# A change to a kernel

A Trainium2 kernel in raw Bass. Each change is traced through the code before it is run; then its result is given, and at the end why.

## The inputs

From the reference program:

~~~python
kernel_name = 'mk_adj_resnorm_d2_adj_r2_7cbf16'
~~~

The reference program's inputs, by name, type and shape:

~~~text
x: float32 [8192, 128]
adj: int32 [8192, 8192]
L0_gnn_w1: float32 [128, 128]
L0_gnn_w2: float32 [128, 128]
L0_gnn_w3: float32 [128, 128]
L0_gnn_bias: float32 [128]
L1_gnn_W: float32 [128, 128]
L1_gnn_b: float32 [128]
L1_gnn_we1: float32 [128, 1]
L1_gnn_be1: float32 [1]
L1_gnn_we2: float32 [128, 1]
L1_gnn_be2: float32 [1]
~~~

## The kernel

This version passes the check below. Parts that the changes do not touch are left out, as marked.

~~~python
import math
from contextlib import ExitStack
import concourse.bass as bass
from concourse import mybir
F32, BF16, F16 = mybir.dt.float32, mybir.dt.bfloat16, mybir.dt.float16
U8, I8, U16, U32, I32 = mybir.dt.uint8, mybir.dt.int8, mybir.dt.uint16, mybir.dt.uint32, mybir.dt.int32
F8A, F8B, F8C = mybir.dt.float8e4, mybir.dt.float8e5, mybir.dt.float8e3
ALU = mybir.AluOpType
ACT = mybir.ActivationFunctionType
AX = mybir.AxisListType.X
ds = bass.ds
P = 128
D = 128
NS = 8
RB = 8
SR = RB * P
JC = 8
CC = JC * P
GT = 4
GR = GT * P
NCH = 8
K = NS * NCH
# ... lines 23 to 33 left out
START = 5
EARLY = {
    0: [(0, [0]), (1, [0])],
    1: [(2, [0, 1]), (0, [1]), (1, [1]), (3, [0, 1])],
    2: [(4, [0, 1, 2]), (0, [2]), (1, [2]), (5, [0, 1, 2])],
    3: [(6, [0, 1, 2, 3]), (7, [0, 1, 2, 3])],
    4: [(8, [0, 1, 2, 3]), (9, [0, 1, 2, 3])],
# ... lines 41 to 47 stand in the diff
        segs += part
        n = sum(len(c) for _, c in part)
        slots += [NCH * (b + 1) + START + (i * NCH // n if n >= 6 else i) for i in range(n)]
        for g, c in part:
            seen.setdefault(g, set()).update(c)
    for g in LATE:
        segs.append((g, [c for c in range(NS) if c not in seen.get(g, ())]))
    early = len(slots)
    slots += [max(K + START, slots[-1] + 1) + i for i in range(16 * NS - early)]
    return segs, slots
SEGS, SLOTS = plan()
LOWS = len(SEGS) - 2 * NS
NQ = len(SEGS)
# ... lines 61 to 69 stand in the diff
HOME = [k % 4 if k < 28 else (0, 1, 4)[(k - 28) % 3] if k < 54 else k % 2 for k in range(K)]
LAST = [max([p for p in range(k) if HOME[p] == HOME[k]], default=None) for k in range(K)]
FILL = [HOME[:k + 1].count(HOME[k]) for k in range(K)]
ASK = [max(-1 if p is None else p for p in LAST[:k + 1]) for k in range(K)]
# ... lines 74 to 81 stand in the diff
NSLOT = SLOTS[-1] + 1
assert NB == 128
def at(k):
    return [m for m in range(NB) if SLOTS[m] == k]
def fresh(m):
    return SLOTS[m] == NCH * (BATCH[m][1] // 2 + 1) + START
def ended(m):
    return [q for q in range(NQ) if END[q] == m]
def build(nc, x, adj, w1, w2, w3, bias, W, b, we1, be1, we2, be2, out):
    N = x.shape[0]
    JB = N // P
    assert N == NS * SR
    with ExitStack() as ctx:
        def sb(name, shape, dt):
            return ctx.enter_context(nc.sbuf_tensor(name, shape, dt))
        def sem(name):
            return ctx.enter_context(nc.semaphore(name))
# ... lines 99 to 104 stand in the diff
        in_raw = sb("adj_in", [P, 4 * 4 * CC], U8)
        seen = sb("seen", [P, 2 * CC], U16)
        pk = sb("packed", [P, CC], U8)
        pkb = sb("packed_bf16", [P, CC], BF16)
        U0 = sb("edge_masks", [P, 2 * JC * GR], U8)
        UP = sb("pos_masks", [P, 2 * JC * GR], U8)
        GN = sb("neg_masks", [P, 2 * JC * GR], U8)
        xg = sb("x_rows", [P, RB, D], F32)
        yT = sb("y_turned", [P, 2, GR], F32)
        X1 = sb("x1", [P, RB, D], F32)
        e1row = sb("e1_row", [P, 2, GR], F32)
        ac = sb("a_c_rows", [P, 2, GR], F32)
        tab = tab_raw[:, :].rearrange("p (c k j d) -> p c k j d", c=NS, k=4, j=JC)
# ... lines 118 to 124 stand in the diff
        v2, out_sb = [v2_0, v2_1], [ob0, ob1]
        parts = sb("part_in", [P, 2, GR], F32)
        part_in = [parts[:, n, :] for n in range(2)]
        x1_in = [U0[:, 2048 * (n + 2):2048 * (n + 3)].bitcast(F32).rearrange("p (t d) -> p t d", d=D)
                 for n in range(2)]
        w1_sb, W_sb, Wd, WT, idf, onesq, hacc, hsq, sq1, sq2, b_sq = [
            sb(n, [P, D], F32)[:, :] for n in
            ("w1_sb", "W_sb", "W_less", "WT", "idf", "onesq", "h_rows", "h_spread", "we1_spread", "we2_spread", "b_sq")]
# ... lines 133 to 162 left out
        adj_row = in_raw[:, :].bitcast(BF16)
        g_adj = UP[:, 0:4096].bitcast(BF16).rearrange("p (t c) -> p t c", t=GT)
        g_adjT = GN[:, 0:4096].bitcast(BF16).rearrange("p (n c) -> p n c", n=2)
        w_sb = [w1_sb] + [GN[:, 4096 + 512 * n:4096 + 512 * (n + 1)].bitcast(F32) for n in range(2)]
        g_xg, y_tmp = xg[:, 0:GT, :], xg[:, GT:, :]
        yT_sb, v_sb = yT8[:, 0:GT, :], yT8[:, GT:, :]
        x1_sb, x1T_sb = X1[:, 0:GT, :], X1[:, GT:, :]
        prob_T = U0[:, 0:2048].bitcast(F32).rearrange("p (t c) -> p t c", t=GT)
        x1_tile, v_tile, out_tile = [U0[:, 2048 + 512 * n:2048 + 512 * (n + 1)].bitcast(F32) for n in range(3)]
        e2_T = U0[0:JB, 3584:4096].bitcast(F32)
        tile_col = U0[:, 4096:4096 + 32].bitcast(F32)
        stats, mv = st2, mv2
        var, sd, rs = var2, sd2, rs2
        e12 = cols[:, 0:2, :]
        tt, lt = cols[:, 2, :], cols[:, 3, :]
# ... lines 178 to 183 stand in the diff
            n = (t % 2) * (D + 1)
            return ps[:, 2 * (f % 2) + t // 2, n:n + D + 1]
        E0, E1 = ps[:, 6, :], ps[:, 7, :]
        E0t, E1t = [e.rearrange("p (t c) -> p t c", t=GT) for e in (E0, E1)]
        y_high, y_low = ps[:, 4, :], ps[:, 5, :]
        y_high_t, y_low_t = [y.rearrange("p (t c) -> p t c", t=GT) for y in (y_high, y_low)]
        homes = [in_raw[:, 0:8192], in_raw[:, 8192:16384],
                 tab_raw[:, 2 * 4 * JC * D:3 * 4 * JC * D].bitcast(U8),
                 tab_raw[:, 3 * 4 * JC * D:4 * 4 * JC * D].bitcast(U8),
                 E_raw[:, (NS - 1) * JB * P:]]
        gate_bufs = [GN[:, 0:4096], GN[:, 4096:8192],
                     yT[:, :, :].rearrange("p h i -> p (h i)").bitcast(U8)]
        def half(k, h):
            return homes[HOME[k]][:, 4096 * h:4096 * (h + 1)]
        def bits_of(S, c):
            n = (S * JB + c * JC) * P
            return E_raw[:, n:n + CC]
        def sems(*names):
            return [sem(n) for n in names]
# ... lines 203 to 206 left out
        s_adj = [sem(f"adj_in_{n}") for n in range(5)]
        s_seen, s_p1, s_p2, s_pk, s_conv, s_turn, s_evac, s_u0, s_l0 = sems(
            "seen", "packed_4", "packed_2", "packed_1", "packed_converted", "packed_turned", "edges_ready",
            "edge_masks_ready", "layer0_multiplied")
        s_y, s_xg, s_xb, s_o, s_v, s_st, s_mv, s_var, s_sd, s_rs, s_nm, s_x1 = sems(
            "y_ready", "xg_in", "xb_ready", "o_ready", "v_ready", "stats_ready", "mean_ready", "var_ready",
            "sd_ready", "rs_ready", "minus_mean_ready", "x1_ready")
        s_x1st, s_pe, s_er, s_e1c, s_e1T, s_e1Tc, s_e1st, s_bd = sems(
            "x1_stored", "e_products", "e_sums", "e1_ready", "e1_turned", "e1_turned_copied", "e1_stored", "b_d_ready")
# ... lines 216 to 222 stand in the diff
        s_min, s_exp, s_z, s_zs, s_ev, s_pst = sems(
            "exponents_ready", "a_c_ready", "z_scaled", "z_added", "z_ready", "part_stored")
        s_pld = [sem(f"part_in_{n}") for n in range(2)]
        s_x1i = [sem(f"x1_in_{n}") for n in range(2)]
        s_proj, s_zr, s_num, s_rd, s_v2, s_st2, s_mv2, s_var2, s_sd2, s_rs2, s_nm2, s_out = sems(
            "projected", "empty_rows", "numerators", "reciprocals", "v2_ready", "stats2_ready", "mean2_ready",
            "var2_ready", "sd2_ready", "rs2_ready", "minus_mean2_ready", "out_ready")
        s_store = [sem(f"out_stored_{n}") for n in range(2)]
# ... lines 231 to 236 left out
        general = {name: sem("general_" + name) for name in names}
# ... lines 238 to 241 left out
        wide_names = ("e2_turned", "e2_copied", "e2_stored", "e2_row_in", "adj_in", "penalty", "score", "leaky",
                      "masked", "max", "max_negated", "exp", "sum", "turned", "copied", "product", "x1_in", "v",
                      "stats", "mean", "var", "sd", "scale", "out", "stored")
        wd = {name: sem("wide_" + name) for name in wide_names}
        W_ALL = 16 * 9
        def ge(eng, s, value):
            if value > 0:
                eng.wait_ge(s, value)
        def block_rows(a, S):
# ... lines 251 to 258 stand in the diff
        def tails(k):
            return [(S, k - 8 * (S + 1)) for S in range(NS) if 0 <= k - 8 * (S + 1) < 8]
        G, NC2 = N // GR, N // GR
        MASKS = [(1.0, w_sb[0]), (2.0, w_sb[1]), (3.0, w_sb[2])]
        NM = len(MASKS)
        def flagged(e):
            e.wait_ge(s_flag, 1)
# ... lines 266 to 268 left out
        def _(e):
            xt = x.rearrange("(j p) f -> p j f", p=P)
            row = lambda a: a.rearrange("(a n) -> a n", a=1).broadcast_to([P, a.shape[0]])
            def x_piece(v):
                e.dma_start(x_in[:, v * JC:(v + 1) * JC, :], block_rows(x, v)).then_inc(s_x, 16)
            def xg_load(S):
                e.dma_start(xg[:, :, :], block_rows(x, S)).then_inc(s_xg, 16)
            x_piece(0)
            for dst, src in [(w1_sb, w1), (W_sb, W), (biases[:, 0:D], row(bias)),
# ... lines 278 to 280 left out
                e.dma_start(dst, src).then_inc(s_w, 16)
# ... lines 282 to 284 left out
                    e.wait_ge(s_adj[HOME[v - 2]], 32 * FILL[v - 2])
                x_piece(v)
            xg_load(0)
            def tail(S):
                e.wait_ge(s_x1, S + 1)
                e.dma_start(block_rows(x1_dram, S), X1[:, :, :]).then_inc(s_x1st, 16)
                e.wait_ge(s_e1Tc, S + 1)
# ... lines 292 to 297 stand in the diff
                if q >= 2:
                    e.wait_ge(s_gate, END[q - 2] + 1)
                    e.wait_ge(s_min, q - 1)
                e.wait_ge(s_e1st, 16 * (g // 2 + 1))
                e.dma_start(e1row[:, q % 2, :],
                            e1_dram[g // 2:g // 2 + 1, GT * (g % 2):GT * (g % 2 + 1), :]
# ... lines 304 to 307 left out
            def part_load(q):
                if PRIOR[q] is None:
                    return
                n = ADDS.index(q)
# ... lines 312 to 315 left out
            def x1_load(f):
                if f < 2:
                    e.wait_ge(s_l0, 2 * K)
                else:
                    e.wait_ge(s_v2, f - 1)
                e.wait_ge(s_x1st, 16 * (LATE[f] // 2 + 1))
                e.dma_start(x1_in[f % 2], group_rows(x1_dram, LATE[f])).then_inc(s_x1i[f % 2], 16)
# ... lines 323 to 332 stand in the diff
                for n in range(len(EARLY[S])):
                    if n == 0:
                        next_rows(S)
                    else:
                        row_of(q)
                    if q:
# ... lines 339 to 346 stand in the diff
            for f in range(2 * NS):
                part_load(LOWS + f)
                x1_load(f)
                if f + 1 < 2 * NS:
                    row_of(LOWS + f + 1)
                if f:
                    store(f - 1)
            store(2 * NS - 1)
            all_stored(e)
            with flagged(e):
                e.dma_start(h_sb, xt).then_inc(g_x, 16)
                for dst, src in ((w_sb[1], w2), (w_sb[2], w3)):
                    e.dma_start(dst, src).then_inc(g_w, 16)
# ... lines 360 to 362 left out
                def turn_of(g):
                    e.wait_ge(S["x1_ready"], g + 1)
                    e.dma_start(x1_dram[ds(g * GR, GR), :].rearrange("(t p) f -> p t f", p=P), x1_sb)\
# ... lines 366 to 378 left out
                with e.Fori(0, JB) as i:
                    e.wait_ge(wd["stored"], 16 * (i + 1))
                    e.dma_start(x1_tile, x1_dram[ds(i * P, P), :]).then_inc(wd["x1_in"], 16)
# ... lines 382 to 385 left out
        def _(e):
            def load(k, h):
# ... lines 388 to 393 left out
                else:
                    e.wait_ge(s_pk, LAST[k] + 1)
                e.dma_start(half(k, h).bitcast(F8C).rearrange("p (b c) -> p b c", b=GT),
                            block_rows(adj, S)[:, GT * h:GT * (h + 1), c * CC:(c + 1) * CC])\
                    .then_inc(s_adj[HOME[k]], 16)
            def loads(k):
                for n in range(K):
# ... lines 401 to 410 left out
            for k in range(K):
# ... lines 412 to 414 left out
            with flagged(e):
                all_stored(e)
                with e.Fori(0, G) as g:
                    e.wait_ge(general["xg_in"], 16 * (g + 1))
                    e.tensor_tensor(g_xg, g_xg, biases[:, 0:D].unsqueeze(1).broadcast_to([P, GT, D]), ALU.add)\
# ... lines 420 to 429 left out
        def _(e):
# ... lines 431 to 435 left out
            def split_rest(v):
                sl = slice(v * JC, (v + 1) * JC)
                e.wait_ge(s_vh, v + 1)
                e.tensor_tensor(x_in[:, sl, :], x_in[:, sl, :], v_hl[:, 0, sl, :], ALU.subtract).then_inc(s_vr, 1)
            def check_and_pack(k):
# ... lines 441 to 455 left out
                ge(e, s_conv, k)
                e.scalar_tensor_tensor(pk[:, :].bitcast(U32), a[:, w:2 * w], 2, a[:, 0:w],
                                       ALU.logical_shift_left, ALU.bitwise_or).then_inc(s_pk, 1)
            def spread(dst, src, h):
                src = src.bitcast(U16).rearrange("p (j i) -> p j i", j=JC)
                dst = dst.bitcast(U16).rearrange("p (j n i) -> p j n i", j=JC, n=GT)
                for n in range(GT):
                    by = 4 - BIT[4 * h + n]
                    shift = ALU.logical_shift_left if by >= 0 else ALU.logical_shift_right
                    ins = e.tensor_scalar(dst[:, :, n, :], src, abs(by), MASK, shift, ALU.bitwise_and)
                return ins
            def edge_masks(k, h):
                e.wait_ge(s_evac, k + 1)
                ge(e, s_l0, 2 * (k - 1) + h + 1)
                spread(U0[:, 4096 * h:4096 * (h + 1)], bits_of(k // NCH, k % NCH), h).then_inc(s_u0, 1)
            def masks(m):
                q, g, c, _, _ = BATCH[m]
                ge(e, s_bat, m - 1)
# ... lines 474 to 480 left out
                e.tensor_tensor(u, u, n, ALU.bitwise_xor).then_inc(s_pos, 1)
            def x_and_bias(S):
                e.wait_ge(s_xg, 16 * (S + 1))
                e.wait_ge(s_w, W_ALL)
                e.tensor_tensor(xg[:, :, :], xg[:, :, :], biases[:, 0:D].unsqueeze(1).broadcast_to([P, RB, D]),
                                ALU.add).then_inc(s_xb, 1)
# ... lines 487 to 493 stand in the diff
                for t in range(RB):
                    ins = e.bn_stats(st0[:, t, :], xg[:, t, :])
                ins.then_inc(s_st, 1)
                e.wait_ge(s_st, S + 1)
                for t in range(RB):
                    ins = e.bn_aggr(mv0[:, t, :], st0[:, t, :])
                ins.then_inc(s_mv, 1)
                e.wait_ge(s_mv, S + 1)
                e.tensor_scalar(var0[:, :], mv0[:, :, 1], EPS, None, ALU.add).then_inc(s_var, 1)
            def rs_of(S):
# ... lines 504 to 506 left out
                e.scalar_tensor_tensor(nm0[:, :], mv0[:, :, 0], -1.0, rs0[:, :], ALU.mult, ALU.mult).then_inc(s_nm, 1)
            def e_sums(S):
                sl = slice(JC * S, JC * (S + 1))
                e.wait_ge(s_x1, S + 1)
                e.wait_ge(s_setc, 1)
                for n, dst in enumerate((yT8, xg[:, :, :])):
                    e.tensor_tensor(dst, X1[:, :, :], u_b[:, n, :].unsqueeze(1).broadcast_to([P, RB, D]),
                                    ALU.mult).then_inc(s_pe, 1)
# ... lines 515 to 517 left out
                e.reduce_sum(t2[:, sl], xg[:, :, :], AX).then_inc(s_er, 1)
                e.wait_ge(s_setc, 2)
                e.wait_ge(s_e1c, 2 * S + 1)
                e.tensor_scalar(e1c[:, sl], e1c[:, sl], c_sum[:, :], None, ALU.add).then_inc(s_e1c, 1)
                e.wait_ge(s_er, S + 1)
                e.tensor_scalar(t2c[:, sl], t2[:, sl], T2MAX, -T2MAX, ALU.min, ALU.max).then_inc(s_t2c, 1)
            def rows_sum(S):
                e.wait_ge(s_x1, S + 1)
                e.wait_ge(s_const, 3)
                ge(e, s_ha, S)
                e.tensor_reduce(h_part[:, 0:D - 1], X1[:, :, 0:D - 1].rearrange("p t d -> p d t"), AX, ALU.add)\
                    .then_inc(s_hp, 1)
# ... lines 530 to 544 stand in the diff
                    if q - 1 < LOWS:
                        e.wait_ge(s_pst, 16 * q)
                    else:
                        e.wait_ge(s_proj, q - LOWS)
                e.wait_ge(s_row[q % 2], 16 * (q // 2 + 1))
                for n, by in enumerate((1.0 - SLOPE, SLOPE - 1.0)):
                    ins = e.tensor_scalar(ac[:, n, :], e1row[:, q % 2, :], by, 0.0, ALU.mult, ALU.min)
                ins.then_inc(s_min, 1)
            def collect(q):
                e.wait_ge(s_exp, q + 1)
                e.wait_ge(s_bat, END[q] + 1)
                for n in range(2):
                    ins = e.tensor_tensor(ac[:, n, :], z_bank(q, n), ac[:, n, :], ALU.mult)
                ins.then_inc(s_z, 1)
                e.wait_ge(s_z, q + 1)
                if PRIOR[q] is not None:
                    n = ADDS.index(q)
                    e.tensor_tensor(ac[:, 0, :], ac[:, 0, :], ac[:, 1, :], ALU.add).then_inc(s_zs, 1)
                    e.wait_ge(s_zs, n + 1)
                    e.wait_ge(s_pld[n % 2], 16 * (n // 2 + 1))
                    e.tensor_tensor(ac[:, 0, :], ac[:, 0, :], part_in[n % 2], ALU.add).then_inc(s_ev, 1)
                else:
                    e.tensor_tensor(ac[:, 0, :], ac[:, 0, :], ac[:, 1, :], ALU.add).then_inc(s_ev, 1)
            def quotients(f):
                e.wait_ge(s_proj, f + 1)
                if f == 0:
                    e.wait_ge(s_hwc, 1)
                    e.wait_ge(s_lo, NS)
                for h in range(2):
                    den = ps[:, 2 * (f % 2) + h, 0:2 * (D + 1)].rearrange("p (t c) -> p t c", c=D + 1)[:, :, D]
# ... lines 575 to 577 left out
                for t in range(GT):
                    ins = e.scalar_tensor_tensor(num[:, t, :], hsumW[:, :], zr[:, t:t + 1], pr(f, t),
                                                 ALU.mult, ALU.add)
# ... lines 581 to 585 left out
                ge(e, s_out, f - 1)
                for t in range(GT):
                    ins = e.scalar_tensor_tensor(v2[f % 2][:, t, :], num[:, t, 0:D], rd[:, t:t + 1], x1_in[f % 2][:, t, :],
                                                 ALU.mult, ALU.add)
                ins.then_inc(s_v2, 1)
            def statistics2(f):
# ... lines 592 to 600 left out
                e.tensor_scalar(var2[:, :], mv2[:, :, 1], EPS, None, ALU.add).then_inc(s_var2, 1)
            def rs2_of(f):
                e.wait_ge(s_sd2, f + 1)
                ge(e, s_out, f)
                e.reciprocal(rs2[:, :], sd2[:, :]).then_inc(s_rs2, 1)
                e.wait_ge(s_rs2, f + 1)
                e.scalar_tensor_tensor(nm2[:, :], mv2[:, :, 0], -1.0, rs2[:, :], ALU.mult, ALU.mult).then_inc(s_nm2, 1)
            def after(m):
                for q in ended(m - 1):
                    collect(q)
                for q in ended(m - 4):
                    if q >= LOWS:
                        quotients(q - LOWS)
                for q in ended(m - 5):
                    if q >= LOWS:
                        statistics2(q - LOWS)
                for q in ended(m - 7):
                    if q >= LOWS:
                        rs2_of(q - LOWS)
            def weights_spread():
                e.wait_ge(s_w, W_ALL)
                e.wait_ge(s_const, 1)
                e.tensor_scalar(sq1, onesq, we[:, 0:1], None, ALU.mult)
                e.tensor_scalar(sq2, onesq, we[:, 1:2], None, ALU.mult)
                e.tensor_scalar(b_sq, onesq, b_col[:, :], None, ALU.mult).then_inc(s_spread, 1)
                e.tensor_scalar(Wd, W_sb, W_sb[:, D - 1:D], None, ALU.subtract).then_inc(s_less, 1)
                e.wait_ge(s_less, 1)
                e.tensor_copy(Wd[:, D - 1:D], b_col[:, :]).then_inc(s_less, 1)
            def weights_copied():
                e.wait_ge(s_setup, 1)
                e.wait_ge(s_ident, 4)
                e.tensor_copy(WTx[:, 0:D], ps[:, 3, 0:D])
                e.tensor_copy(WTx[:, D:D + 1], idf[:, D - 1:D])
                e.tensor_copy(WT, ps[:, 3, D:2 * D])
                e.tensor_copy(u_b[:, :, :].rearrange("p k d -> p (k d)"), ps[:, 3, 2 * D:4 * D])
                e.tensor_copy(u12[:, :], ps[:, 4, 0:2])
                e.tensor_tensor(c12[:, :], ps[:, 4, 2:4], biases[:, 2 * D:2 * D + 2], ALU.add).then_inc(s_setc, 1)
                e.wait_ge(s_setc, 1)
                e.tensor_tensor(c_sum[:, :], c12[:, 0:1], c12[:, 1:2], ALU.add).then_inc(s_setc, 1)
            def h_sum():
                e.wait_ge(s_hc, 1)
                e.tensor_copy(h_col[:, :], ps[:, 3, 0:1]).then_inc(s_hcc, 1)
                e.wait_ge(s_hcc, 1)
                e.tensor_scalar(hsq, onesq, h_col[:, :], None, ALU.mult).then_inc(s_hsq, 1)
            def h_sum_copied():
                e.wait_ge(s_hw, 1)
                e.tensor_copy(hsumW[:, :], ps[:, 3, 0:D + 1]).then_inc(s_hwc, 1)
            def bounds():
                e.wait_ge(s_seen, K + 1)
                e.tensor_scalar(seen[:, :], seen[:, :], ODD, None, ALU.bitwise_and).then_inc(s_odd, 1)
                e.wait_ge(s_er, NS)
                e.tensor_scalar(t2n, t2, -1.0, None, ALU.mult).then_inc(s_neg2, 1)
# ... lines 653 to 657 left out
                e.reduce_max(top[:, 0:1], seen[:, :], AX).then_inc(s_top, 1)
            def flag_of():
                e.wait_ge(s_all, 1)
                e.tensor_scalar(fl[:, 0:1], tops[:, 0:1], 1.0, None, ALU.is_ge).then_inc(s_flp, 1)
                e.tensor_tensor(fl[:, 1:2], tops[:, 1:2], tops[:, 2:3], ALU.max).then_inc(s_flp, 1)
                e.wait_ge(s_flp, 2)
                e.scalar_tensor_tensor(flag[:, :], fl[:, 1:2], T2MAX, fl[:, 0:1], ALU.is_gt, ALU.max)\
# ... lines 665 to 671 stand in the diff
                        masks(m)
                        after(m)
                if 1 <= k <= NCH:
                    split_rest(k - 1)
                if k < K:
# ... lines 677 to 682 stand in the diff
                for S, off in tails(k):
                    if off == 2:
                        statistics(S)
                    if off == 3:
                        e_sums(S)
                if 1 <= k <= K:
                    edge_masks(k - 1, 1)
# ... lines 690 to 692 left out
                        after(m)
                if k == 2:
                    weights_spread()
                if k == 4:
                    weights_copied()
                for S, off in tails(k):
                    if off == 0:
# ... lines 700 to 712 stand in the diff
                if k == K + 9:
                    h_sum()
                if k == K + 10:
                    h_sum_copied()
                if k == K + 16:
                    bounds()
                if k == K + 18:
# ... lines 720 to 722 left out
            with flagged(e):
# ... lines 724 to 726 left out
                e.tensor_tensor(h_sb, h_sb, g_v[:, :, 0:D], ALU.subtract).then_inc(g_vr, 1)
                def dve_y(n):
                    e.tensor_scalar(y_tmp, y_low_t, 1.0 / LO, None, ALU.mult).then_inc(S["y_half"], 1)
                    e.wait_ge(S["y_half"], n + 1)
                    e.tensor_tensor(yT_sb, y_high_t, y_tmp, ALU.add).then_inc(S["y_ready"], 1)
                def dve_v(n, g, first_product, final_product):
# ... lines 733 to 737 left out
                    e.tensor_tensor(v_sb, E1t, g_xg if first_product else v_sb, ALU.add).then_inc(S["v_ready"], 1)
                    if final_product:
# ... lines 740 to 749 left out
                        e.tensor_scalar(var[:, :], mv[:, :, 1], EPS, None, ALU.add).then_inc(S["var_ready"], 1)
                def dve_x1(g):
# ... lines 752 to 754 left out
                    for t in range(GT):
                        ins = e.tensor_scalar(x1_sb[:, t, :], v_sb[:, t, :], mv[:, t, 0:1], rs[:, t:t + 1],
                                              ALU.subtract, ALU.mult)
                    ins.then_inc(S["x1_ready"], 1)
                def dve_h(g):
                    e.wait_ge(S["h_ready"], g + 1)
                    e.tensor_tensor(h_sb[:, ds(g * GT, GT), :], E0t,
                                    biases[:, D:2 * D].unsqueeze(1).broadcast_to([P, GT, D]), ALU.add)
                def dve_e(g):
                    e.wait_ge(S["e_ready"], g + 1)
                    e.tensor_tensor(e12[:, :, ds(g * GT, GT)], E1[:, 0:2 * GT].rearrange("p (t k) -> p k t", k=2),
                                    c12[:, :].unsqueeze(2).broadcast_to([P, 2, GT]), ALU.add).then_inc(S["e_copied"], 1)
# ... lines 767 to 786 left out
                with e.Fori(0, JB) as i:
                    e.wait_ge(wd["adj_in"], 16 * (i + 1))
                    e.tensor_scalar(adj_row, adj_row, 0.0, NO_EDGE, ALU.is_le, ALU.mult).then_inc(wd["penalty"], 1)
                    e.wait_ge(wd["score"], i + 1)
                    e.scalar_tensor_tensor(score, score, SLOPE, score, ALU.mult, ALU.max)\
# ... lines 792 to 794 left out
                    e.tensor_tensor(score, score, adj_row, ALU.add).then_inc(wd["masked"], 1)
# ... lines 796 to 798 left out
                    e.tensor_scalar(nm, mx, -1.0, None, ALU.mult).then_inc(wd["max_negated"], 1)
# ... lines 800 to 802 left out
                    e.reciprocal(rden, den).then_inc(wd["scale"], 1)
                    e.wait_ge(wd["scale"], 2 * i + 1)
                    e.wait_ge(wd["x1_in"], 16 * (i + 1))
                    e.wait_ge(wd["product"], NC2 * (i + 1))
                    e.scalar_tensor_tensor(v_tile, E1[:, 0:D], rden, x1_tile, ALU.mult, ALU.add).then_inc(wd["v"], 1)
# ... lines 808 to 813 left out
                    e.tensor_scalar(w_var, mv[:, 0, 1:2], EPS, None, ALU.add).then_inc(wd["var"], 1)
                    e.wait_ge(wd["sd"], i + 1)
                    e.reciprocal(w_rs, w_sd).then_inc(wd["scale"], 1)
                    e.wait_ge(wd["scale"], 2 * i + 2)
                    e.tensor_scalar(out_tile, v_tile, mv[:, 0, 0:1], w_rs, ALU.subtract, ALU.mult)\
# ... lines 819 to 821 left out
        def _(e):
            def split_high(v):
                sl = slice(v * JC, (v + 1) * JC)
                e.wait_ge(s_x, 16 * (v + 1))
                e.activation(v_hl[:, 0, sl, :], x_in[:, sl, :], ACT.Copy).then_inc(s_vh, 1)
            def split_low(v):
                sl = slice(v * JC, (v + 1) * JC)
                e.wait_ge(s_vr, v + 1)
                e.activation(v_hl[:, 1, sl, :], x_in[:, sl, :], ACT.Copy, scale=LOW).then_inc(s_vl, 1)
            def convert(k):
                e.wait_ge(s_pk, k + 1)
                ge(e, s_turn, k)
                e.activation(pkb[:, :].rearrange("p (j q) -> p j q", j=JC),
                             pk[:, :].rearrange("p (q j) -> p j q", j=JC), ACT.Copy).then_inc(s_conv, 1)
            def edges_of(k):
# ... lines 837 to 839 left out
                if k >= (NS - 1) * NCH:
                    e.wait_ge(s_pk, GUEST[4] + 1)
                e.activation(bits_of(k // NCH, k % NCH), psT, ACT.Copy).then_inc(s_evac, 1)
            def gates(m):
                q, g, c, _, _ = BATCH[m]
                if HELD[m] is not None:
                    e.wait_ge(s_bat, HELD[m] + 1)
                if GATE[m] == 2:
                    e.wait_ge(s_er, NS)
                e.wait_ge(s_row[q % 2], 16 * (q // 2 + 1))
                e.wait_ge(s_er, max(c, g // 2) + 1)
                for j in range(JC):
                    n = GR * j
                    ins = e.activation(gate_bufs[GATE[m]][:, n:n + GR].bitcast(I8), e1row[:, q % 2, :], ACT.Sign,
                                       bias=t2[:, JC * c + j:JC * c + j + 1])
                ins.then_inc(s_gate, 1)
            def y_of(S):
# ... lines 857 to 862 stand in the diff
                e.activation(sd0[:, :], var0[:, :], ACT.Sqrt).then_inc(s_sd, 1)
# ... lines 864 to 870 stand in the diff
                                       scale=rs0[:, t:t + 1])
                ins.then_inc(s_x1, 1)
            def b_d_of(S):
                sl = slice(JC * S, JC * (S + 1))
                e.wait_ge(s_t2c, S + 1)
                e.activation(bq[:, sl], t2c[:, sl], ACT.Exp, bias=ln_q[:, :]).then_inc(s_bd, 1)
                e.activation(dq[:, sl], t2c[:, sl], ACT.Exp, bias=ln_q[:, :], scale=SLOPE).then_inc(s_bd, 1)
            def e1_spread(S):
                q = FRESH[S]
                ge(e, s_gate, 0 if q < 2 else END[q - 2] + 1)
                ge(e, s_min, q - 1)
                e.wait_ge(s_e1sp, S + 1)
                e.activation(e1row[:, q % 2, :], ps[:, 3, :], ACT.Copy).then_inc(s_row[q % 2], 16)
            def e1_turned(S):
                e.wait_ge(s_e1T, S + 1)
                ge(e, s_e1st, 16 * S)
                e.activation(e1T[:, :], ps[0:RB, 3, 0:P], ACT.Copy).then_inc(s_e1Tc, 1)
# ... lines 888 to 905 stand in the diff
            def sd2_of(f):
                e.wait_ge(s_var2, f + 1)
                e.activation(sd2[:, :], var2[:, :], ACT.Sqrt).then_inc(s_sd2, 1)
            def out_of(f):
                e.wait_ge(s_nm2, f + 1)
                if f >= 2:
                    e.wait_ge(s_store[f % 2], 16 * (f // 2))
                for t in range(GT):
                    ins = e.activation(out_sb[f % 2][:, t, :], v2[f % 2][:, t, :], ACT.Identity, bias=nm2[:, t:t + 1],
                                       scale=rs2[:, t:t + 1])
                ins.then_inc(s_out, 1)
            def after(m):
                for q in ended(m - 1):
                    a_c(q)
                for q in ended(m - 6):
                    if q >= LOWS:
                        sd2_of(q - LOWS)
                for q in ended(m - 8):
                    if q >= LOWS:
                        out_of(q - LOWS)
            e.wait_ge(s_const, 1)
            for k in range(NSLOT):
                for S, off in tails(k):
                    if off == 3:
                        x1_of(S)
                if 1 <= k <= K:
# ... lines 932 to 934 left out
                for S, off in tails(k):
                    if off == 4:
# ... lines 937 to 941 left out
                for S, off in tails(k):
                    if off == 2:
                        sd_of(S)
                if k < K:
                    convert(k)
                if k < NCH:
                    split_high(k)
# ... lines 949 to 958 stand in the diff
                        e1_spread(S)
                for m in at(k + 1):
                    if fresh(m):
                        gates(m)
                    after(m)
            for m in range(NB, NB + AFTER):
                after(m)
            with flagged(e):
# ... lines 967 to 969 left out
                e.activation(g_v[:, :, 0:D], h_sb, ACT.Copy).then_inc(g_vh, 1)
                e.wait_ge(g_vr, 1)
                e.activation(g_v[:, :, D:2 * D], h_sb, ACT.Copy, scale=LO).then_inc(g_vl, 1)
                e.sem_inc(g_evac, 2)
                with e.Fori(0, G) as g:
                    for m in range(NM):
                        with e.Fori(0, NC2) as c:
                            k = (g * NM + m) * NC2 + c
                            for i in range(2):
                                e.wait_ge(g_turn, 2 * k + i + 3)
                                e.activation(g_adjT[:, i, :], ps[:, 2 * i:2 * i + 2, :], ACT.Copy).then_inc(g_evac, 1)
# ... lines 981 to 983 left out
                    e.activation(x1T_sb, E0t, ACT.Copy).then_inc(S["x1T_ready"], 1)
                nm, w_var, w_sd = [tile_col[:, n:n + 1] for n in (1, 4, 5)]
                e.wait_ge(wd["e2_turned"], 2)
                e.activation(e2_T, E0[0:JB, 0:P], ACT.Copy).then_inc(wd["e2_copied"], 1)
                e.wait_ge(wd["e2_row_in"], 16)
                with e.Fori(0, JB) as i:
# ... lines 990 to 993 left out
                    with e.Fori(0, NC2) as c:
                        e.wait_ge(wd["turned"], i * NC2 + c + 1)
                        e.activation(prob_T, E0t, ACT.Copy).then_inc(wd["copied"], 1)
# ... lines 997 to 999 left out
        def _(e):
            def layer0(k, h):
# ... lines 1002 to 1007 left out
                for j in range(JC):
                    n = 4096 * h + GR * j
                    for i, kind in enumerate((F8A, F8B)):
                        ins = e.matmul(ps[:, h, :], v_hl[:, i, JC * c + j, :], U0[:, n:n + GR].bitcast(kind),
                                       start=c == 0 and j == 0 and i == 0,
                                       stop=c == NCH - 1 and j == JC - 1 and i == 1)
                ins.then_inc(s_l0, 1)
            def turn(k):
                e.wait_ge(s_conv, k + 1)
                ge(e, s_evac, k)
                for j in range(JC):
                    ins = e.transpose(psT[:, j * P:(j + 1) * P], pkb[:, j * P:(j + 1) * P], idb[:, :])
                ins.then_inc(s_turn, 1)
# ... lines 1021 to 1033 stand in the diff
                e.wait_ge(s_v, 2 * S + 2)
                e.transpose(ps[0:RB, 3, 0:P], e1c[:, JC * S:JC * (S + 1)], idf).then_inc(s_e1T, 1)
            def e1_spread(S):
                e.wait_ge(s_e1Tc, S + 1)
                for t in range(GT):
                    ins = e.matmul(ps[:, 3, t * P:(t + 1) * P], idf[0:RB, t:t + 1].broadcast_to([RB, P]), e1T[:, :],
                                   start=True, stop=True)
# ... lines 1041 to 1047 stand in the diff
                        e.wait_ge(s_setc, 1)
                e.wait_ge(s_pos, m + 1)
                both = UP[:, 4096 * (m % 2):4096 * (m % 2 + 1)], gate_bufs[GATE[m]]
                for j in range(JC):
                    n = GR * j
                    for k, mask in enumerate(both):
                        for i in range(2):
                            ins = e.matmul(z_bank(q, k), tab[:, c, 2 * k + i, j, :], mask[:, n:n + GR].bitcast(F8A),
                                           start=first and j == 0 and i == 0, stop=final and j == JC - 1 and i == 1)
                ins.then_inc(s_bat, 1)
            def project(f):
                e.wait_ge(s_ev, LOWS + f + 1)
                if f == 0:
                    e.wait_ge(s_y, 2 * NS)
                elif f == 1:
                    e.wait_ge(s_hwc, 1)
                    e.wait_ge(s_v, 2 * NS)
# ... lines 1065 to 1069 left out
            def after(m):
                for q in ended(m - 2):
                    if q >= LOWS:
                        project(q - LOWS)
            def weights():
# ... lines 1075 to 1077 left out
                e.transpose(ps[:, 3, 0:D], Wd, idf)
                e.transpose(ps[:, 3, D:2 * D], W_sb, idf)
                e.matmul(ps[:, 3, 2 * D:3 * D], sq1, W_sb, start=True, stop=True)
                e.matmul(ps[:, 3, 3 * D:4 * D], sq2, W_sb, start=True, stop=True)
                e.matmul(ps[:, 4, 0:2], W_sb, we[:, :], start=True, stop=True)
                e.matmul(ps[:, 4, 2:4], b_sq, we[:, :], start=True, stop=True).then_inc(s_setup, 1)
            def h_sum():
                e.wait_ge(s_ha, NS)
                e.wait_ge(s_e1Tc, NS)
                e.matmul(ps[:, 3, 0:1], hacc, onesq[:, 0:1], start=True, stop=True).then_inc(s_hc, 1)
            def h_sum_rows():
                e.wait_ge(s_hsq, 1)
                e.matmul(ps[:, 3, 0:D + 1], hsq, WTx[:, :], start=True, stop=True).then_inc(s_hw, 1)
            e.wait_ge(s_ident, 4)
            for k in range(NSLOT):
# ... lines 1093 to 1099 stand in the diff
                        e1_spread(S)
                if 2 <= k < K + 2:
                    layer0(k - 2, 1)
                for m in at(k):
                    if not fresh(m):
                        batch(m)
                        after(m)
                if k < K:
                    turn(k)
                for m in at(k):
                    if fresh(m):
                        batch(m)
                        after(m)
# ... lines 1113 to 1118 stand in the diff
                    weights()
                if k == K + 8:
                    h_sum()
                if k == K + 9:
                    h_sum_rows()
            for m in range(NB, NB + AFTER):
                after(m)
            with flagged(e):
# ... lines 1127 to 1131 left out
                def g_chunk(g, m, c, start, stop):
# ... lines 1133 to 1135 left out
                    for i in range(2):
                        for jj in range(2):
                            for t in range(GT):
                                j = 2 * i + jj
                                ins = e.matmul(ps[:, 2 * i + jj, t * P:(t + 1) * P], g_adj[:, t, j * P:(j + 1) * P],
# ... lines 1141 to 1194 left out
def kernel(**inputs):
# ... lines 1196 to 1200 left out
    for name in _INS:
        a = np.ascontiguousarray(inputs[name])
        arrays[name] = a
        args.append(nc.dram_tensor(name, a.shape, mybir.dt.from_np(a.dtype), kind="ExternalInput").ap())
    out = nc.dram_tensor("out", inputs["x"].shape, F32, kind="ExternalOutput").ap()
    build(nc, *args, out)
    return run(nc, [arrays], core_ids=[0]).results[0]["out"]
~~~

## The check

Each version is built for the chip and then run in the instruction-level simulator with its race detector on. The run must end, and the outputs must be finite and agree with the reference within bounds. A version can fail by a data race, a semaphore race, a deadlock, NaN or inf, wrong values, a read of memory that it has not written, or a refusal by the build. The simulator fills memory that was never written with NaN and refuses most reads of bytes that still belong to an earlier tile. The race detector takes semaphore waits and drains, with what follows from them, as order. Queue order serves between TensorE's matmuls and transposes, except in the row-tile case below; on another engine it does not order a compute instruction's write after an earlier compute instruction's read, whatever the distance. It also counts as data races, when nothing orders them, two engines on one PSUM bank and 32-partition quadrant, reads included; two matmuls from different row tiles of one tiling mode into one bank and quadrant; and two Pool instructions in which different Q7 cores both read or both write the same 16 partitions, the cores being counted from each operand's start partition. A wait on an engine's compute instruction covers its earlier compute instructions. Most reads of SBUF or PSUM bytes last written under another tensor's name are refused, padding included.

## Change 1, to the kernel above

~~~diff
--- before.py
+++ after.py
@@ -41,7 +41,7 @@
     5: [(10, [0, 1, 2, 3]), (11, [0, 1, 2, 3])],
     6: [(12, [0, 1, 2, 3]), (13, [0, 1, 2, 3])],
 }
-LATE = [2, 14] + [g for g in range(2 * NS) if g not in (2, 14)]
+LATE = [2, 3, 0, 1] + list(range(4, 2 * NS))
 def plan():
     segs, slots, seen = [], [], {}
     for b, part in EARLY.items():
@@ -61,9 +61,6 @@
 BATCH = [(q, g, c, i == 0, i == len(cols) - 1)
          for q, (g, cols) in enumerate(SEGS) for i, c in enumerate(cols)]
 NB = len(BATCH)
-PAIR = [b for b in BATCH if b[0] in (LOWS, LOWS + 1)]
-N0 = BATCH.index(PAIR[0])
-BATCH[N0:N0 + len(PAIR)] = [b for b in PAIR if b[2] < 4] + [b for b in PAIR if b[2] >= 4]
 END = [max(m for m in range(NB) if BATCH[m][0] == q) for q in range(NQ)]
 PRIOR = [max([p for p in range(q) if SEGS[p][0] == SEGS[q][0]], default=None) for q in range(NQ)]
 ADDS = [q for q in range(NQ) if PRIOR[q] is not None]
@@ -74,8 +71,7 @@
 GUEST = {n: max(k for k in range(K) if HOME[k] == n) for n in (2, 3, 4)}
 FRESH = [sum(len(EARLY[b]) for b in range(S)) for S in range(NS - 1)]
 AFTER = 9
-AGAIN = (4, 5, 6)
-BUILD = {4: K + 3, 5: K + 5, 6: K + 7, 7: K + 9}
+STAGED = (4, 5, 6)
 ROOM = max(m for m in range(NB) if SLOTS[m] <= K + START) + 3
 GATE = [m % 2 if m < ROOM else (2, (ROOM - 2) % 2, (ROOM - 1) % 2)[(m - ROOM) % 3] for m in range(NB)]
 HELD = [max([p for p in range(m) if GATE[p] == GATE[m]], default=None) for m in range(NB)]
@@ -99,6 +95,7 @@
         x1_dram = nc.dram_tensor("x1_scratch", (N, D), F32).ap()
         e1_dram = nc.dram_tensor("e1_scratch", (NS, RB, P), F32).ap()
         e2_dram = nc.dram_tensor("e2_scratch", (JB, P), F32).ap()
+        tab_dram = nc.dram_tensor("table_scratch", (len(STAGED), 2, P, JC * D), F32).ap()
         part_dram = nc.dram_tensor("part_scratch", (2 * NS, P, GR), F32).ap()
         E_raw = sb("edges", [P, NS * JB * P], U8)
         tab_raw = sb("tables", [P, NS * 4 * JC * D], F16)
@@ -118,7 +115,6 @@
         v_hl = tab_raw[:, 4 * 4 * JC * D:].rearrange("p (k j d) -> p k j d", k=2, j=JB)
         x_in = E_raw[:, 4 * JB * P:].bitcast(F32).rearrange("p (j d) -> p j d", d=D)
         yT8 = yT[:, :, :].rearrange("p h (t d) -> p (h t) d", d=D)
-        xr = [in_raw[:, 4096 * n:4096 * (n + 1)].bitcast(F32).rearrange("p (t d) -> p t d", d=D) for n in range(3)]
         num = in_raw[:, 0:4 * GT * (D + 1)].bitcast(F32).rearrange("p (t d) -> p t d", d=D + 1)
         v2_0, v2_1, ob0, ob1 = [in_raw[:, 4096 + 2048 * n:4096 + 2048 * (n + 1)].bitcast(F32)
                                 .rearrange("p (t d) -> p t d", d=D) for n in range(4)]
@@ -178,6 +174,8 @@
         ps = ctx.enter_context(nc.psum_tensor("ps", [P, 8, GR], F32))
         psT = ps[:, 2, :].bitcast(BF16)
         o_bank = ps[:, 3, :].rearrange("p (t c) -> p t c", t=GT)
+        def o_of_bank(S, h):
+            return ps[:, 2, :].rearrange("p (t c) -> p t c", t=GT) if h and S == NS - 1 else o_bank
         def z_bank(q, k):
             return ps[:, 4 + 2 * (q % 2) + k, :]
         def pr(f, t):
@@ -216,7 +214,8 @@
         s_hi, s_lo, s_hp, s_ha = sems("table_high", "tables_ready", "h_part", "h_rows_added")
         s_half, s_e1sp = sems("packed_4_half", "e1_spread")
         s_t2c = sem("t2_bounded")
-        s_xr = [sem(f"x1_again_{n}") for n in range(3)]
+        s_tabst = sem("table_stored")
+        s_tabin = [sem(f"table_in_{n}") for n in STAGED]
         s_row = [sem(f"e1_row_in_{n}") for n in range(2)]
         s_gate, s_unp, s_neg, s_pos, s_bat = sems(
             "gates_ready", "bits_spread", "neg_ready", "pos_ready", "batch_multiplied")
@@ -251,8 +250,11 @@
             return a[S * SR:(S + 1) * SR, :].rearrange("(p t) f -> p t f", t=RB)
         def group_rows(a, g):
             return block_rows(a, g // 2)[:, GT * (g % 2):GT * (g % 2 + 1), :]
-        def table_source(S):
-            return xr[S - 4] if S in AGAIN else X1
+        def table_place(S, k):
+            if S in STAGED:
+                return (yT, xg)[k // 2][:, :, :].rearrange("p a b -> p (a b)").bitcast(F16)\
+                    .rearrange("p (k j d) -> p k j d", k=2, j=JC)[:, k % 2]
+            return tab[:, S, k]
         def all_stored(e):
             for n in range(2):
                 e.wait_ge(s_store[n], 16 * NS)
@@ -292,6 +294,12 @@
                 e.dma_start(e1_dram[S], e1T[:, :]).then_inc(s_e1st, 16)
             def next_rows(S):
                 e.wait_ge(s_er, S + 1)
+                if S in STAGED:
+                    for n in range(2):
+                        e.wait_ge(s_lo, S + 1)
+                        e.dma_start(tab_dram[S - 4, n], (yT, xg)[n][:, :, :].rearrange("p a b -> p (a b)"))\
+                            .then_inc(s_tabst, 16)
+                    e.wait_ge(s_tabst, 16 * (2 * (S - 3)))
                 xg_load(S + 1)
             def row_of(q):
                 g = SEGS[q][0]
@@ -323,10 +331,12 @@
             def store(f):
                 e.wait_ge(s_out, f + 1)
                 e.dma_start(group_rows(out, LATE[f]), out_sb[f % 2]).then_inc(s_store[f % 2], 16)
-            def x1_again(n):
-                e.wait_ge(s_pk, K)
-                e.wait_ge(s_x1st, 16 * (n + 5))
-                e.dma_start(xr[n], block_rows(x1_dram, n + 4)).then_inc(s_xr[n], 16)
+            def table_load(S):
+                e.wait_ge(s_l0, 2 * K)
+                e.wait_ge(s_tabst, 16 * 2 * (S - 3))
+                for n in range(2):
+                    e.dma_start(tab[:, S, 2 * n:2 * n + 2].rearrange("p k j d -> p (k j d)").bitcast(F32),
+                                tab_dram[S - 4, n]).then_inc(s_tabin[S - 4], 16)
             q = 0
             for S in range(NS - 1):
                 tail(S)
@@ -339,8 +349,8 @@
                         part_store(q - 1)
                     part_load(q)
                     q += 1
-            for n in range(3):
-                x1_again(n)
+            for S in STAGED:
+                table_load(S)
             row_of(LOWS)
             tail(NS - 1)
             part_store(LOWS - 1)
@@ -487,7 +497,7 @@
             def v_of(S, h):
                 e.wait_ge(s_xb, S + 1)
                 e.wait_ge(s_o, 2 * S + h + 1)
-                e.tensor_tensor(xg[:, GT * h:GT * (h + 1), :], o_bank, xg[:, GT * h:GT * (h + 1), :], ALU.add)\
+                e.tensor_tensor(xg[:, GT * h:GT * (h + 1), :], o_of_bank(S, h), xg[:, GT * h:GT * (h + 1), :], ALU.add)\
                     .then_inc(s_v, 1)
             def statistics(S):
                 e.wait_ge(s_v, 2 * S + 2)
@@ -530,15 +540,14 @@
                 e.wait_ge(s_hp, S + 1)
                 e.tensor_tensor(hacc[:, 0:D - 1], hacc[:, 0:D - 1], h_part[:, 0:D - 1], ALU.add).then_inc(s_ha, 1)
             def low(S):
-                src = table_source(S)
                 for k, f in ((0, bq), (2, dq)):
+                    hi, lo = table_place(S, k), table_place(S, k + 1)
                     e.wait_ge(s_hi, 2 * S + k // 2 + 1)
                     for t in range(RB):
                         j = JC * S + t
-                        e.scalar_tensor_tensor(tab[:, S, k + 1, t, 0:D - 1], src[:, t, 0:D - 1], f[:, j:j + 1],
-                                               tab[:, S, k, t, 0:D - 1], ALU.mult, ALU.subtract)
-                    ins = e.tensor_tensor(tab[:, S, k + 1, :, D - 1], f[:, JC * S:JC * (S + 1)],
-                                          tab[:, S, k, :, D - 1], ALU.subtract)
+                        e.scalar_tensor_tensor(lo[:, t, 0:D - 1], X1[:, t, 0:D - 1], f[:, j:j + 1],
+                                               hi[:, t, 0:D - 1], ALU.mult, ALU.subtract)
+                    ins = e.tensor_tensor(lo[:, :, D - 1], f[:, JC * S:JC * (S + 1)], hi[:, :, D - 1], ALU.subtract)
                 ins.then_inc(s_lo, 1)
             def exponents(q):
                 if q:
@@ -665,7 +674,7 @@
                     .then_inc(s_flag, 1)
             for k in range(NSLOT):
                 for S, off in tails(k):
-                    if off == 2:
+                    if off == 2 and S < NS - 1:
                         v_of(S, 0)
                 for m in at(k):
                     if not fresh(m):
@@ -677,6 +686,8 @@
                     check_and_pack(k)
                 for S, off in tails(k):
                     if off == 2:
+                        if S == NS - 1:
+                            v_of(S, 0)
                         v_of(S, 1)
                 if 1 <= k <= K:
                     edge_masks(k - 1, 0)
@@ -700,13 +711,10 @@
                         x_and_bias(S)
                     if off == 2:
                         rs_of(S)
-                    if off == 4 + min(S, 1) and S < 4:
+                    if off == 4 + min(S, 1):
                         low(S)
                     if off == 5:
                         rows_sum(S)
-                for S in BUILD:
-                    if k == BUILD[S] + 1:
-                        low(S)
                 for m in at(k):
                     for q in ended(m):
                         exponents(q)
@@ -857,6 +865,8 @@
                 for h in range(2):
                     e.wait_ge(s_l0, 2 * (NCH * S + NCH - 1) + h + 1)
                     ge(e, s_er, S)
+                    if S - 1 in STAGED:
+                        e.wait_ge(s_tabst, 16 * (2 * (S - 4)))
                     e.activation(yT[:, h, :], ps[:, h, :], ACT.Copy, scale=1.0 / HIGH).then_inc(s_y, 1)
             def sd_of(S):
                 e.wait_ge(s_var, S + 1)
@@ -864,7 +874,7 @@
             def x1_of(S):
                 e.wait_ge(s_nm, S + 1)
                 ge(e, s_ha, S)
-                ge(e, s_lo, min(S, 4))
+                ge(e, s_lo, S)
                 ge(e, s_x1st, 16 * S)
                 for t in range(RB):
                     ins = e.activation(X1[:, t, :], xg[:, t, :], ACT.Identity, bias=nm0[:, t:t + 1],
@@ -888,18 +898,15 @@
             def high(S):
                 if S in GUEST:
                     e.wait_ge(s_pk, GUEST[S] + 1)
-                if S in AGAIN:
-                    e.wait_ge(s_xr[S - 4], 16)
-                    e.wait_ge(s_l0, 2 * K)
-                else:
-                    e.wait_ge(s_x1, S + 1)
+                e.wait_ge(s_x1, S + 1)
+                e.wait_ge(s_er, S + 1)
                 e.wait_ge(s_bd, 2 * (S + 1))
-                src = table_source(S)
                 for k, f in ((0, bq), (2, dq)):
+                    hi = table_place(S, k)
                     for t in range(RB):
                         j = JC * S + t
-                        e.activation(tab[:, S, k, t, 0:D - 1], src[:, t, 0:D - 1], ACT.Copy, scale=f[:, j:j + 1])
-                    e.activation(tab[:, S, k, :, D - 1], f[:, JC * S:JC * (S + 1)], ACT.Copy).then_inc(s_hi, 1)
+                        e.activation(hi[:, t, 0:D - 1], X1[:, t, 0:D - 1], ACT.Copy, scale=f[:, j:j + 1])
+                    e.activation(hi[:, :, D - 1], f[:, JC * S:JC * (S + 1)], ACT.Copy).then_inc(s_hi, 1)
             def a_c(q):
                 e.wait_ge(s_min, q + 1)
                 e.activation(ac[:, :, :], ac[:, :, :], ACT.Exp).then_inc(s_exp, 1)
@@ -949,10 +956,7 @@
                 for S, off in tails(k):
                     if off == 1:
                         y_of(S)
-                    if off == 4 and S < 4:
-                        high(S)
-                for S in BUILD:
-                    if k == BUILD[S]:
+                    if off == 4:
                         high(S)
                 for S, off in tails(k):
                     if off == 4 and S < NS - 1:
@@ -1021,13 +1025,15 @@
             def o_of(S, h):
                 e.wait_ge(s_y, 2 * S + h + 1)
                 if h:
-                    e.wait_ge(s_v, 2 * S + 1)
+                    if S < NS - 1:
+                        e.wait_ge(s_v, 2 * S + 1)
                 elif S:
                     e.wait_ge(s_e1Tc, S)
                 else:
                     e.wait_ge(s_setc, 1)
+                bank = o_of_bank(S, h)
                 for t in range(GT):
-                    ins = e.matmul(o_bank[:, t, :], yT[:, h, t * P:(t + 1) * P], w1_sb, start=True, stop=True)
+                    ins = e.matmul(bank[:, t, :], yT[:, h, t * P:(t + 1) * P], w1_sb, start=True, stop=True)
                 ins.then_inc(s_o, 1)
             def e1_turn(S):
                 e.wait_ge(s_e1c, 2 * S + 2)
@@ -1041,7 +1047,10 @@
                 ins.then_inc(s_e1sp, 1)
             def batch(m):
                 q, g, c, first, final = BATCH[m]
-                e.wait_ge(s_lo, c + 1)
+                if c in STAGED:
+                    e.wait_ge(s_tabin[c - 4], 32)
+                else:
+                    e.wait_ge(s_lo, c + 1)
                 if first:
                     ge(e, s_ev, q - 1)
                     if q == 0:
@@ -1093,7 +1102,7 @@
                 if 2 <= k < K + 2:
                     layer0(k - 2, 0)
                 for S, off in tails(k):
-                    if off == 2:
+                    if off == 2 and S < NS - 1:
                         o_of(S, 1)
                 for S, off in tails(k):
                     if off == 4 and S < NS - 1:
@@ -1113,6 +1122,8 @@
                 for S, off in tails(k):
                     if off == 1:
                         o_of(S, 0)
+                        if S == NS - 1:
+                            o_of(S, 1)
                     if off == 3:
                         e1_turn(S)
                 if k == 3:
~~~

### Trace

1. The hunks in order.
- `LATE` becomes 2, 3, 0, 1, 4..15.
- The `PAIR` reordering of `BATCH` goes, which changes the batch order in segments `LOWS` and `LOWS + 1`.
- `AGAIN` and `BUILD` go; `STAGED = (4, 5, 6)` comes.
- DRAM `tab_dram` [3, 2, P, 1024] F32 is new.
- The `xr` views of `in_raw` go.
- `o_of_bank(S, h)` selects PSUM bank 2 for S = 7, h = 1, else bank 3.
- `s_xr` (3) goes; `s_tabst` (1) and `s_tabin` (3) come.
- `table_place` puts tables 4..6 in `yT` (k 0, 1) and `xg` (k 2, 3), the others in `tab`.
- `next_rows` stores both buffers; `table_load` replaces `x1_again`.
- Vector: `v_of` uses the new bank, with `v_of(7, 0)` later within its slot, `low` uses the new places, and `low(S)` runs at off 4 or 5 for every S.
- Scalar: `y_of` waits on `s_tabst`, `x1_of` waits for `s_lo` = S, and `high` waits for `s_x1` and `s_er` and runs at off 4 for every S.
- TensorE: `o_of` gets the second bank, `batch` waits on `s_tabin`, and `o_of(7, 1)` moves to off 1.

2. Shapes. `yT` is [P, 2, 512] F32 and `xg` is [P, 8, 128] F32, 4096 bytes per partition each. As F16 that is 2048 = 2·8·128 elements, so `(k j d)` with k = 2 fits. `tab[:, S, 2n:2n+2]` is 2048 contiguous F16 = 1024 F32, equal to `tab_dram[S - 4, n]`. SBUF gains no tensor, and the semaphores grow by one. Operands are legal.

3. Does `high(S)` overwrite live `yT`/`xg` data for S = 4? It now has `e.wait_ge(s_er, S + 1)`. `s_er` is raised on the last reduce in `e_sums`, after the products and sums there on Vector. `s_x1` ≥ 5 covers Scalar's own read of `xg`. `o_of` reads of `yT` precede `s_v`, which precedes the statistics and x1. This closes.

4. Do the stores finish before the buffers are reused? For S = 4 Sync waits `s_lo` ≥ 5, issues two DMAs and waits `s_tabst` ≥ 16·2 = 32 before `xg_load(5)`. `y_of(5)` waits 16·2·(5−4) = 32, and `y_of(7)` waits 96, the total after S = 6. Two DMAs share one semaphore, but only their full sum is awaited, and the next pair is issued after that wait. No partial count can satisfy it.

5. Can Sync's new `s_lo` wait lock against Vector? With S = 4, `low(4)` stands at slot 45. What Sync defers behind it includes `xg_load(5)`, needed by `x_and_bias(5)` at slot 48, and `part_store(FRESH[4] - 1)`, needed by `exponents(FRESH[4])`. Segment (8, [0..3]) has slots 45, 46, 47, 48, so that call falls at slot 48, after `low(4)`. The segment ending at slot 44 had its row load and `part_store(10)` queued in the previous round. No cycle arises here, provided `low(4)` is reached.

6. Is `high(4)` reached and released? `tails(k)` yields off = k − 8(S+1). Off 4 gives slots 12, 20, 28, 36, 44, 52, 60, 68 for S = 0..7. Formerly S = 4 was built at `K + 3` = 67. The first wait of `high`, kept by the diff, is
`if S in GUEST: e.wait_ge(s_pk, GUEST[S] + 1)`.
`GUEST = {n: max(k ... HOME[k] == n) for n in (2, 3, 4)}`, so key 4 exists, although home 4 is a part of `E_raw`, not table 4.
- Home 2: k < 28 with k % 4 == 2, last 26. `high(2)` at slot 28 needs `s_pk` ≥ 27.
- Home 3: last 27. `high(3)` at slot 36 needs 28.
- Home 4: k in 28..53 with (k − 28) % 3 == 2. 51 gives 23 % 3 = 2; 52 gives 0; 53 gives 1; k ≥ 54 uses homes 0 and 1. The last is 51. `high(4)` at slot 44 needs `s_pk` ≥ 52.

7. Can `s_pk` reach 52 while Scalar stands in slot 44? `s_pk` is raised once per `check_and_pack(k)`, whose final instruction is preceded by `ge(e, s_conv, k)`. `s_conv` is raised by Scalar's `convert(k)`, one per slot. In Scalar's slot 44, `if k < K: convert(k)` comes before `high`, so converts 0..44 are issued and `s_conv` reaches 45. Vector can finish pack 45 (needs 45), giving `s_pk` = 46. Pack 46 needs `s_conv` ≥ 46, that is `convert(45)`, which is in Scalar's slot 45, behind the blocked wait. Hence `s_pk` stops at 46 at most, below 52. Scalar waits for Vector's pack 51, and Vector waits for Scalar's convert 45. Vector may stop even sooner, in `low(4)` at slot 45, on `s_hi` ≥ 9. The cycle depends on no timing.

8. Do the earlier guests survive? At slot 28 Scalar has issued `convert(28)`, so `s_pk` can reach 30 ≥ 27. At slot 36 it can reach 38 ≥ 28. Both pass, which fits the first four tables keeping their old slots.

9. Could a race in changed code come before slot 44? For S < 4 `table_place` returns `tab`, as before. `x1_of` with `ge(e, s_lo, S)` asks the same as `min(S, 4)` up to S = 4. The added `s_er` waits only strengthen order. `LATE` and `PAIR` affect only batches from `LOWS` on, past slot 68. Nothing executed up to the block is less ordered than it was.

10. Remaining places. Bank 2 for `o_of(7, 1)` at slot 65 follows Scalar's evacuation of `psT` for chunk 63 only if some wait links them. `s_y` = 16 requires `s_l0` = 128, which requires `edge_masks(63, ·)`, and that waits `s_evac` ≥ 64. This closes. `table_load` writes the `v_hl` bytes after `s_l0` ≥ 2K, and `batch` takes the full 32 of `s_tabin`. Both close.

11. The first failure is expected to be the certain standstill of step 7: the unchanged guest wait, harmless at slot 67, now stands at slot 44 and asks for pack 51. The table stores, loads and the second o bank look sound but are not reached. The forecast is a deadlock.

Verdict before the run: it deadlocks (chance of passing: 2 in 100).

### Result

The version deadlocked.

~~~text
DeadlockException: Deadlock detected!
simulate(): machine quiescent with 5 timeline(s) still parked — deadlock:
  Core 0: DVE waits for ACT, ACT waits for DVE.
  The program has branches, so an instruction said to be still to come may never run.
  Core 0: DVE is stuck at I-2720 (EventSemaphore, just before kernel.py:475): edges_ready (Sem122) is 44 and must be >= 45. ACT I-6311 (Activation, kernel.py:850) would add 1, but comes 34 instructions after I-6272, where ACT is stuck; 19 more instructions would add to it.
  Core 0: ACT is stuck at I-6272 (EventSemaphore, just before kernel.py:908): packed_1 (Sem119) is 46 and must be >= 52. DVE I-2794 (TensorScalarPtr, kernel.py:467) would add 1, but comes 55 instructions after I-2720, where DVE is stuck; 17 more instructions would add to it.
  Core 0: SP is stuck at I-175 (DMACopy, kernel.py:300): tables_ready (Sem146) is 4 and must be >= 5. DVE I-2766 (TensorTensor, kernel.py:550) would add 1, but comes 38 instructions after I-2720, where DVE is stuck; 3 more instructions would add to it.
  Core 0: PL is stuck at I-706 (DMACopy, kernel.py:406): packed_1 (Sem119) is 46 and must be >= 47. DVE I-2794 (TensorScalarPtr, kernel.py:467) would add 1, but comes 55 instructions after I-2720, where DVE is stuck; 17 more instructions would add to it.
  Core 0: PE is stuck at I-10975 (EventSemaphore, just before kernel.py:1023): packed_converted (Sem120) is 45 and must be >= 46. ACT I-6325 (Activation, kernel.py:842) would add 1, but comes 45 instructions after I-6272, where ACT is stuck; 18 more instructions would add to it.
~~~

## Trying a fix

Steps 6 and 7 found this fault. ACT's line holds `packed_1` at 46 against 52, which is `GUEST[4] + 1`; DVE's line holds `edges_ready` at 44 against 45. Table 4 is now staged in `yT` and `xg`, so `high(4)` must skip the wait for home 4.

~~~diff
--- before.py
+++ after.py
@@ -897,5 +897,5 @@
                 e.activation(e1T[:, :], ps[0:RB, 3, 0:P], ACT.Copy).then_inc(s_e1Tc, 1)
             def high(S):
-                if S in GUEST:
+                if S in GUEST and S not in STAGED:
                     e.wait_ge(s_pk, GUEST[S] + 1)
                 e.wait_ge(s_x1, S + 1)
~~~

`high(4)` writes no byte of an adjacency home, and `edges_of` keeps its own wait for home 4, so no order is lost. Tables 2 and 3 keep theirs. `high(4)` then needs only `s_x1`, `s_er` and `s_bd`, all reachable by slot 44. The risk is a second fault in paths that never ran: the table stores and loads, bank 2 for `o_of(7, 1)`, and the new late batch order. Their waits appear to close, so passing is likely. Chance of passing: 85 in 100.

The patched version passed the check.

The run confirms that without the wait for home 4 the program ends without a race or deadlock and with right values; it was not run on a chip. The patch cures the fault: `high(4)` writes only `yT` and `xg`, so no needed order goes, and the staging stays whole. It gives up nothing of the change. No other printed place looks up `GUEST` by table number. The added `s_er` wait and the second o bank were not tested alone.

## Why change 1 failed

The rule comes from the code and the message: an engine must not wait for a count whose remaining increments depend on instructions behind that wait in its own queue. Before the change, slot `K + 3` was the protection: all 64 converts stood ahead of `high(4)` on ACT, so the packs could complete.

A chip would hang too (not run): the Trainium skill's page on debugging hangs names unsatisfiable semaphore waits as a cause.

The trace in hindsight. The forecast was right. Steps 6 and 7 decided it.

Step 7 misplaces DVE's stop. "Vector waits for Scalar's convert 45" is not what happens: DVE waits for `edges_ready` ≥ 45 at 44. "Vector may stop even sooner, in `low(4)`" also misses: I-2720 is in `edge_masks(44, 0)`, and the `tables_ready` increment I-2766 comes 38 instructions later. The cycle and its ACT side are unaffected.

The patched version keeps the staging, the shared `s_tabst` and the second o bank, so its pass bears out the closings of steps 3, 4, 5 and 10 as far as the check goes. Step 3 leans partly on `e_sums` lines left out.

To carry over. When a change moves a block to an earlier slot, re-evaluate every wait the block keeps: compute its threshold and check that the increments do not depend on later instructions of the waiting engine. Check also that a lookup key still means the same thing, here a home number used as a table number.
